# A change to a kernel

A Trainium2 kernel in raw Bass. Each change is traced through the code before it is run; then its result is given, and at the end why.

## The inputs

From the reference program:

~~~python
kernel_name = 'mk_adaln_attn_ffn_d2_seqx_r8_00ec2e'
~~~

The reference program's inputs, by name, type and shape:

~~~text
x: float32 [4, 256, 256]
fside_BxSxS_0: float32 [4, 256, 256]
cond_512: float32 [4, 64]
L0_cond_w: float32 [256]
L0_cond_u: float32 [256]
L0_attn_Wq: float32 [256, 256]
L0_attn_bq: float32 [256]
L0_attn_Wk: float32 [256, 256]
L0_attn_bk: float32 [256]
L0_attn_Wv: float32 [256, 256]
L0_attn_bv: float32 [256]
L0_attn_Wo: float32 [256, 256]
L0_attn_bo: float32 [256]
L0_cond2_w: float32 [256]
L0_cond2_u: float32 [256]
L0_ffn_W1: float32 [1024, 256]
L0_ffn_b1: float32 [1024]
L0_ffn_W2: float32 [256, 1024]
L0_ffn_b2: float32 [256]
L1_cond_w: float32 [256]
L1_cond_u: float32 [256]
L1_attn_Wq: float32 [256, 256]
L1_attn_Wk: float32 [256, 256]
L1_attn_Wv: float32 [256, 256]
L1_attn_Wb: float32 [256, 16]
L1_attn_bb: float32 [16]
L1_attn_Wo: float32 [256, 256]
L1_cond2_w: float32 [256]
L1_cond2_u: float32 [256]
L1_ffn_wg: float32 [256, 8]
L1_ffn_fc1_w: float32 [8, 256, 1024]
L1_ffn_fc1_b: float32 [8, 1024]
L1_ffn_fc2_w: float32 [8, 1024, 256]
L1_ffn_fc2_b: float32 [8, 256]
~~~

## The kernel

This version passes the check below. Parts that the changes do not touch are left out, as marked.

~~~python
from contextlib import ExitStack
import numpy as np
import concourse.bass as bass
from concourse import mybir
F32 = mybir.dt.float32
F32R = mybir.dt.float32r
BF16 = mybir.dt.bfloat16
I32 = mybir.dt.int32
ALU = mybir.AluOpType
ACT = mybir.ActivationFunctionType
AX = mybir.AxisListType
P = 128
B, T, D = 4, 256, 256
N = B * T
CT = D // P
H = 16
HD = D // H
HALF = HD // 2
QT = T // P
VW = HD + 1
NW = 2
NV = 3
GH = 4
NG = H // GH
NGS = (H // GH, 3 * H // GH)
HID = 1024
MT = HID // P
E = 8
CAP = 2 * N // E
TD = 64
NT = N // P
BLK = 32
NB = P // BLK
NS = T // BLK
HQ = 4
Q4 = H // HQ
QP = Q4 // 2
KG = 9
KP = 8
NK = 3
VB = Q4 * HD + Q4
RUNS_Q = ((0, 1), (0, 2), (1, 3), (0, 1))
RUNS_K = ((0, 2), (0, 2), (0, 1), (2, 3))
SROWS = sum(hi - lo for lo, hi in RUNS_Q) * HD
MROWS = SROWS + 2
MASKED = -1e30
NO_KEY = 1e20
TWO_BF16_ONES = float(np.array([0x3F803F80], np.uint32).view(np.float32)[0])
EXP30 = float(np.exp(np.float32(30.0)))
ROUND = 12582912.0
QMAX = 7.0
THRESHOLD = 0.05
SCORE_SCALE = 1.0 / HD ** 0.5
PRODUCTS = ((0, 0), (0, 1), (1, 0))
RINGS = {
    ("proj", 0): ("big", ("act", "dve")), ("proj", 1): ("mid", ("dve",)), ("vproj", None): ("mid", ("act", "dve")),
    ("scores", 0): ("big", ("dve",)), ("scores", 1): ("mid", ("dve",)),
    ("probs", 0): ("big", ("act",)), ("probs", 1): ("mid", ("act",)),
    ("kscores", None): ("mid", ("act",)), ("kdiag", None): ("mid", ("act",)), ("kprobs", None): ("mid", ("act",)),
    ("pv", 0): ("big", ("act",)), ("pv", 1): ("mid", ("act",)),
    ("otr", 0): ("big", ("dve",)), ("otr", 1): ("mid", ("dve",)),
    ("oT", 0): ("big", ("act",)), ("oT", 1): ("mid", ("act",)),
    ("wo", 0): ("big", ("dve",)), ("wo", 1): ("mid", ("dve",)),
    ("fc1", None): ("big", ("act",)), ("fc2", None): ("big", ("act",)),
    ("count", None): ("mid", ("act",)), ("ytok", None): ("mid", ("act",)), ("xtok", None): ("mid", ("act",)), ("dispT", None): ("small", ("dve",)),
    ("up", None): ("duo", ("dve",)), ("down", None): ("rest", ("dve",)),
    ("max", None): ("small", ("act",)), ("kmax", None): ("small", ("act",)),
    ("solve", None): ("small", ("dve",)),
    ("route", None): ("mid", ("dve",)), ("rank", None): ("small", ("dve",)),
    ("slots", None): ("small", ("dve",)), ("gates", None): ("small", ("dve",)),
}
BANKS = {"big": ((0, 1, 2), (3, 4, 5)), "mid": ((0,), (1,), (2,), (3,)), "small": ((6,), (7,)),
         "duo": ((0, 1), (3, 4)), "rest": ((2,), (5,))}
def ring_of(step):
    if (step[0], None) in RINGS:
        return RINGS[step[0], None]
    return RINGS.get((step[0], step[1] if len(step) > 1 else None))
def group_blocks(g):
    return (7,) if g < 2 else ((0, 6), (1, 5), (2, 4))[g // 2 - 1] if g < 8 else (3,)
def group_heads(g):
    return (0, Q4) if g == 8 else (g % 2 * QP, g % 2 * QP + QP)
def later_blocks(g):
    return ((0,), (1, 6), (2, 5), (3, 4))[g // 2]
def score_heads(j):
    t, r = divmod(j, 3)
    return (4 * t, 4 * t + 4) if r == 2 else (4 * t + 2 * r, 4 * t + 2 * r + 2)
def spread(chain, ahead):
    o = []
    for i, unit in enumerate(chain):
        o += [unit] + ahead[i * len(ahead) // len(chain):(i + 1) * len(ahead) // len(chain)]
    return o
def first_layer():
    units = [(0, 2), (1, 0), (0, 3), (1, 1), (2, 0), (2, 1), (1, 2), (3, 0), (2, 2), (1, 3), (3, 1), (2, 3), (3, 2), (3, 3)]
    stream = [("wkv", *units[0])]
    for i, unit in enumerate(units):
        stream += [("wkv", *units[i + 1])] if i + 1 < len(units) else []
        stream += [("back", *unit), ("weigh", *unit)]
    stream = iter(stream)
    order, vector = [], []
    def both(*steps):
        order.extend(steps)
        vector.extend(steps)
    def others(*steps):
        order.extend(steps)
    def vec(*steps):
        vector.extend(steps)
    def recur(n=1):
        for _ in range(n):
            step = next(stream)
            both(step)
            if step[0] == "wkv":
                both(("scale", *step[1:]))
    both(("keys", 0), ("values", 0), ("wkv", 0, 0), ("scale", 0, 0), ("keys", 1), ("back", 0, 0), ("weigh", 0, 0), ("gate", 0, 0))
    both(("values", 1), ("wkv", 0, 1), ("scale", 0, 1), ("back", 0, 1))
    others(("proj", 0, 0))
    vec(("proj", 0, 0))
    both(("largest", 0), ("split", 0, 0), ("weigh", 0, 1), ("gate", 0, 1), ("keys", 2), ("keys", 3), ("values", 2))
    recur(1)
    others(("proj", 0, 1))
    both(("values", 3), ("largest", 1))
    vec(("proj", 0, 1))
    both(("scores", 0, 0, 0), ("limit", 0), ("limit", 1))
    recur(1)
    both(("scores", 0, 0, 1), ("split", 0, 1), ("scores", 0, 0, 2))
    recur(1)
    both(("scores", 0, 0, 3), ("minus", 0, 0), ("max", 0, 0), ("ternary", 0))
    recur(1)
    for b in range(B):
        nxt, third, last = b + 1 < B, b + 2 < B, b - 1
        if third:
            both(("gate", 0, b + 2))
        both(("probs", 0, b, 0))
        if nxt:
            both(("scores", 0, b + 1, 0))
        if b:
            both(("oT", 0, last))
        recur()
        both(("probs", 0, b, 1))
        if nxt:
            both(("scores", 0, b + 1, 1))
        if third:
            others(("proj", 0, b + 2))
        if b:
            others(("wo", 0, last))
        recur()
        if third:
            vec(("proj", 0, b + 2))
        if b:
            vec(("wo", 0, last))
            both(("gate", 1, last))
        else:
            both(("ternary", 1))
        both(("probs", 0, b, 2))
        if nxt:
            both(("scores", 0, b + 1, 2))
        recur()
        both(("probs", 0, b, 3))
        if nxt:
            both(("scores", 0, b + 1, 3), ("minus", 0, b + 1))
        if b:
            others(("fc1", last, 0), ("fc1", last, 1))
        if nxt:
            others(("max", 0, b + 1))
        if third:
            both(("split", 0, b + 2))
        recur()
        recur()
        both(("pv", 0, b))
        if b == 0:
            both(("alpha", 0), ("alpha", 1))
        recur()
        if b:
            others(("fc2", last))
        others(("otr", 0, b))
        recur()
        if b:
            vec(("fc2", last))
        vec(("otr", 0, b))
        if b < B - 1:
            recur()
    last = B - 1
    both(("oT", 0, last))
    recur(2)
    both(("wo", 0, last), ("gate", 1, last))
    others(("fc1", last, 0), ("fc1", last, 1), ("fc2", last))
    for step in stream:
        both(step)
        if step[0] == "wkv":
            both(("scale", *step[1:]))
    vec(("fc2", last))
    both(("quant",))
    return order, vector
def make_order():
    def groups(kind, layer, b):
        n = {"kscores": KG, "kprobs": KP}.get(kind, NGS[layer])
        return [(kind, layer, b, j) for j in range(n)]
    o = first_layer()[0]
    def vproj(b):
        return [("vproj", b, 0), ("vproj", b, 1)]
    def pv(b):
        return [("pv", 1, b, 0), ("pv", 1, b, 1)]
    def otr(b):
        return [[("otr", 1, b, 0)], [("otr", 1, b, 1)]]
    def keys_then_queries(b):
        return [("proj", 1, b, 1), ("split", 1, b, 1), ("proj", 1, b, 0), ("split", 1, b, 0)]
    o += [("requant", 0), ("gate", 2, 0)] + keys_then_queries(0) + [("qload", 0)] + vproj(0) + [("requant", 1), ("gate", 2, 1)]
    o += keys_then_queries(1) + [("qload", 1)] + vproj(1) + [("requant", 2), ("requant", 3), ("gate", 2, 2)]
    o += groups("kscores", 1, 0) + [("kmax", 1, 0)] + groups("scores", 1, 0)[:6] + [("kdiag", 0, 0), ("kdiag", 0, 1), ("den", 0), ("blocks", 0)]
    o += groups("kprobs", 1, 0) + groups("scores", 1, 0)[6:] + [("minus", 1, 0), ("max", 1, 0)]
    o += groups("kscores", 1, 1) + [("kmax", 1, 1)] + keys_then_queries(2)
    o += [("kdiag", 1, 0), ("kdiag", 1, 1), ("den", 1), ("blocks", 1)] + groups("kprobs", 1, 1) + groups("probs", 1, 0) + [("qload", 2)] + vproj(2)
    def one_each(steps):
        return [[step] for step in steps]
    def queries(b):
        return one_each(groups("scores", 1, b)) + [[("minus", 1, b), ("max", 1, b)]]
    def out(b):
        return [[("oT", 1, b)], [("wo", 1, b), ("gate", 3, b)]]
    p1, p2, p3 = (one_each(groups("probs", 1, b)) for b in range(1, B))
    def inverted(b):
        return one_each(groups("kscores", 1, b)) + [[("kmax", 1, b)]], [[("kdiag", b, 0)], [("kdiag", b, 1), ("den", b), ("blocks", b)]]
    (k2, d2), (k3, d3) = inverted(2), inverted(3)
    ahead = [k2 + [[("gate", 2, 3)], [("proj", 1, 3, 1), ("split", 1, 3, 1)]] + d2 + [[("proj", 1, 3, 0), ("split", 1, 3, 0)]] + one_each(vproj(3))
             + queries(1),
             k3 + otr(0) + d3 + p1[:4] + [[("oT", 1, 0)]] + p1[4:8] + out(0)[1:] + p1[8:] + [[("qload", 3)]] + queries(2),
             otr(1) + p2[:4] + [[("oT", 1, 1)]] + p2[4:8] + out(1)[1:] + p2[8:]
             + queries(3),
             otr(2) + p3[:4] + [[("oT", 1, 2)]] + p3[4:8] + out(2)[1:] + p3[8:]]
    for b in range(B):
        solve = [[("inverse", b), ("solve", b, 0, 0), ("solve", b, 0, 1)]]
        for s in range(1, NS):
            solve += [[(kind, b, s - (kind == "update"), half) for half in range(2)] for kind in ("update", "solve")]
        o += sum(spread(solve, ahead[b]), [])
        if b + 2 < B:
            o += groups("kprobs", 1, b + 2)[:6]
        else:
            o += [("route", i) for i in range(B - 1) if b == B - 1] + [("count",)] * (b == B - 1)
        o += pv(b)
        if b + 2 < B:
            o += groups("kprobs", 1, b + 2)[6:]
    last = sum(out(B - 1), [])
    o += [("wfirst", 0, 0), ("otr", 1, B - 1, 0), ("otr", 1, B - 1, 1), ("wsplit", 0, 0), last[0], ("wfirst", 0, 1)] + last[1:]
    o += [("wfirst", 1, 0), ("wsplit", 0, 1), ("route", B - 1)] + [("ytok", i) for i in range(B)] + [("xtok", i) for i in range(B)]
    o += [("wfirst", 1, 1), ("choice", 0), ("choice", 1), ("rank", 0), ("rank", 1), ("onehot", 0), ("slots", 0), ("gather", 0)]
    o += [("wsplit", 1, 0), ("weights",), ("dispT", 0), ("gates", 0), ("up", 0, 0), ("onehot", 1), ("onehot", 2), ("slots", 1), ("gather", 1)]
    o += [("slots", 2), ("gather", 2), ("hsplit", 0, 0), ("up", 0, 1), ("wsplit", 1, 1), ("dispT", 1), ("onehot", 3), ("slots", 3)]
    for e in range(E - 2):
        o += [("hsplit", e, 1), ("wsplit", e + 2, 0), ("up", e + 1, 0), ("dispT", e + 2)]
        more = [("gather", e + 3)] if e + 3 < E else []
        o += more + [("hsplit", e + 1, 0), ("down", e, 0), ("down", e, 1)] + [("onehot", n) for n in range(e + 4, min(E, e + 5))]
        o += [("wsplit", e + 2, 1), ("up", e + 1, 1)] + [("slots", n) for n in range(e + 4, min(E, e + 5))]
    o += [("hsplit", E - 2, 1), ("up", E - 1, 0), ("hsplit", E - 1, 0), ("down", E - 2, 0), ("down", E - 2, 1), ("up", E - 1, 1),
          ("hsplit", E - 1, 1), ("down", E - 1, 0), ("down", E - 1, 1)]
    return o
ORDER = make_order()
def lag(order):
    o, held, solving = [], [], False
    for step in order:
        if step[0] == "den":
            o += held
            held = []
        chain = step[0] in ("inverse", "update", "solve", "den", "blocks")
        if step[0] == "inverse":
            solving = True
        if solving and not chain:
            if step[0:2] == ("gate", 2):
                o.append(step)
                continue
            if step[0] == "minus" or step[0] == "kscores" and step[3] == KG - 1:
                o += held + [step]
                held = []
                continue
# ... lines 272 to 279 left out
        if step[0] in ("update", "solve") and step[-1] == 1 or not solving:
# ... lines 281 to 283 left out
DVE_ORDER = lag(first_layer()[1] + ORDER[len(first_layer()[0]):])
assert all([s for s in DVE_ORDER if s[0] == k] == [s for s in ORDER if s[0] == k]
           for k in ("wkv", "weigh", "gate", "minus", "split"))
assert [s for s in DVE_ORDER if ring_of(s) and ring_of(s)[0] == "big" and "dve" in ring_of(s)[1]] == \
    [s for s in ORDER if ring_of(s) and ring_of(s)[0] == "big" and "dve" in ring_of(s)[1]]
def count_rings():
    seen = {r: 0 for r in BANKS}
    freed = {(r, s, e): 0 for r in BANKS for s in range(len(BANKS[r])) for e in ("act", "dve")}
    last = {}
    out = {}
    for step in ORDER:
# ... lines 295 to 298 left out
        n = seen[ring]
        slot = n % len(BANKS[ring])
        before = {}
        for bank in BANKS[ring][slot]:
            before.update(last.get(bank, {}))
        seen[ring] += 1
        after = {}
# ... lines 306 to 312 left out
USE = count_rings()
NUMBER = {}
for _step in ORDER:
    NUMBER[_step] = sum(1 for s in NUMBER if s[0] == _step[0])
CONSTS = {"ident": P, "tri": P, "ones": P, "cos": T, "sin": CT * T, "masks": 4 * P, "rev": E,
          "trash": 2 * NT}
CONST_W = sum(CONSTS.values())
CONST_AT = {}
# ... lines 321 to 324 left out
COLS = {"w": 4 * CT, "u": 4 * CT, "bq": CT, "bk": CT, "bo": CT, "b1": MT, "b2": CT, "fb1": E * MT}
COL_W = sum(COLS.values())
COL_AT = {}
# ... lines 328 to 331 left out
PARTS_W = 2 * 2 * (CT * HID + MT * D + MT * CAP + CT * CAP)
def program(nc, d):
    with ExitStack() as ctx:
        def sem(name):
            return ctx.enter_context(nc.semaphore(name))
        words = (nc.sbuf_usable_end - nc.sbuf_base) // 4 - 16
        with nc.sbuf_tensor("arena", [P, words], F32) as arena:
            pass
        ctx.enter_context(nc.sbuf_tensor("below_parts", [P, words - PARTS_W], F32))
        psum = ctx.enter_context(nc.psum_tensor("psum", [P, 8, 512], F32))
        top = [0]
        def take(n, at=None):
            if at is None:
                at, top[0] = top[0], top[0] + n
                assert top[0] <= words, (top[0], words)
            return arena[:, at:at + n]
        def v3(ap, a):
            return ap.rearrange("p (a b) -> p a b", a=a)
# ... lines 350 to 356 left out
        QK, KQ, QK_STRICT, KQ_STRICT = range(4)
# ... lines 358 to 365 left out
        G = [v3(take(CT * N), CT) for _ in range(2)]
# ... lines 367 to 387 left out
        otok = v3(take(QT * D), QT)
        oT = v3(take(CT * T), CT)
        mnegs = {k: take(QT * H) for k in ("max", "kmax")}
        mparts = {k: take(QT * H).bitcast(BF16) for k in ("max", "kmax")}
        mT = [take(P // 2).bitcast(BF16) for _ in range(2)]
        rec = take(QT * H)
# ... lines 394 to 419 left out
        def oraw(layer, b):
            return v3(oraw0 if layer == 0 else invT[b % 2], 4)
# ... lines 422 to 436 left out
        def parts_of(name, rows, n):
            return [[ctx.enter_context(nc.sbuf_tensor(f"{name}_{which}_parts{i}", [P, rows, n], F32R))
                     for which in ("first", "second")] for i in range(2)]
# ... lines 440 to 442 left out
        w_parts = [fc1_parts, parts_of("fc2", MT, D)]
        rows_order = [s for s in ORDER if s[0] in ("max", "kmax")]
        tern_flat = take(CT * HID, at=r1 + 4 * (H * T // 2))
        oraw0 = take(QT * H * 32, at=r1 + 5 * (H * T // 2))
# ... lines 447 to 449 left out
        def tern_tmp(i):
            return v3(tern_flat, (CT, MT)[i])
        def tern_junk(i):
            return v3(prob_flat[:, i * CT * HID:(i + 1) * CT * HID], (CT, MT)[i])
        def tern_part(i, k):
            return small[:, 8 + 3 * i + k:9 + 3 * i + k]
        def limit(i, k):
            return small[:, 24 + 2 * i + k:25 + 2 * i + k]
        def x_count(g, b):
            return (g - 1) * B + b + 1
        def stack_of(name, layer, b):
            return b % (NK if layer and name == "k" else 2)
        def stack_count(name, layer, b):
            loads = [(l, i) for l in range(layer + 1) for i in range(B) if (l, i) <= (layer, b) and (l or name != "kq")
                     and stack_of(name, l, i) == stack_of(name, layer, b)]
            return 16 * len(RUNS_Q) * len(loads)
        def row_count(name, layer, b):
            n = b // 2 + 1
            if layer and name == "q":
                n += B // 2
            return 16 * n * (1 if name == "q" else HQ)
        R = {}
        rt_at = [0]
        def ra(n):
            rt_at[0] += n
            return rt[:, rt_at[0] - n:rt_at[0]]
# ... lines 476 to 489 left out
        def big(slot, bank):
            return psum[:, 3 * slot + bank, :]
        def wide(slot):
            return psum[:, 3 * slot:3 * slot + 2, :]
        def bank_of(slot):
            return psum[:, slot, :]
        def one(layer, slot):
            return bank_of(slot) if layer else wide(slot)[:, 0, :]
        def heads_of(layer, slot, j):
            if layer:
                first, last = score_heads(j)
                n = last - first
                return [(n == QP, first, last, bank_of(slot).rearrange("p (h t) -> p h t", h=n))]
            return [(True, j * GH, (j + 1) * GH, wide(slot).rearrange("p a (h t) -> p (a h) t", h=2)),
                    (False, j * GH, (j + 1) * GH, big(slot, 2).rearrange("p (h t) -> p h t", h=GH))]
        def block_cols(slot, heads, most, n):
            at = 0 if n == most else heads * most
            return bank_of(slot)[:, at:at + heads * n].rearrange("p (q n) -> p q n", q=heads)
        def score_cols(slot, g, s):
            first, last = group_heads(g)
            return block_cols(slot, last - first, (group_blocks(g)[-1] + 1) * BLK, (s + 1) * BLK)
        def later_cols(slot, g, s):
            return block_cols(slot, QP, T - (later_blocks(g)[0] + 1) * BLK, T - (s + 1) * BLK)
        def acc(half):
            return psum[:, 4 + half, :].rearrange("p (q i) -> p q i", q=QP)
        def single(slot):
            return psum[:, 6 + slot, :]
# ... lines 517 to 522 left out
        ones_ready = sem("ones_rows_ready")
# ... lines 524 to 536 left out
        parts_ready = [sem(f"{n}_parts_ready") for n in ("q", "k")]
# ... lines 538 to 574 left out
        HALVES = [slice(i * H // 2, (i + 1) * H // 2) for i in range(2)]
        def bt(b):
            return slice(b * T, (b + 1) * T)
        def wait_done(eng, step, by):
            ring, slot, n, before, after = USE[step]
            eng.wait_ge(freed[ring, slot, by], after[by])
        def wait_pe(eng, step):
            eng.wait_ge(written[USE[step][0]], USE[step][2] + 1)
        Z_PER_B = 2 * (NS - 1)
        def z_count(b, s, half):
            return Z_PER_B * b + 2 * (s - 1) + half + 1
        def upd_count(b, s, half):
            return Z_PER_B * b + 2 * s + half + 1
        @block.sync
        def _(sp):
# ... lines 590 to 603 left out
            def load_half(e, i):
                if e >= NW:
                    sp.wait_ge(w_second[i], e - NW + 1)
                sp.dma_start(fcw[e % NW][i], d[("fc1", "fc2")[i]][e]).then_inc(w_loaded[e % NW], 16)
            def load_expert(e):
                for i in range(2):
                    load_half(e, i)
            def load_stack(name, layer, b, i, runs):
                at = stack_of(name, layer, b)
                rows = d["parts"][layer * B + b, i].rearrange("a c (e h) t -> (a c e) h t", h=H)
                r = 0
                for lo, hi in runs:
                    sp.dma_start(stack[name, at][r:r + (hi - lo) * HD, :, :], rows[lo * HD:hi * HD, :, :]
                                 ).then_inc(stacked[name, at], 16)
                    r += (hi - lo) * HD
            for step in ORDER:
                kind = step[0]
                if kind == "split":
                    layer, b = step[1:3]
                    n = layer * B + b
                    of = step[3:] or (1, 0)
                    for o in of:
                        sp.wait_ge(parts_ready[o], n + 1)
                        sp.dma_start(d["parts"][n, 1 - o].rearrange("a c p t -> p a c t"),
                                     part[:, o].rearrange("p a (c t) -> p a c t", c=CT)).then_inc(parts_stored[o], 16)
                    if 1 in of:
                        sp.wait_ge(parts_stored[1], 16 * (n + 1))
                        if layer == 0 and b >= 2:
                            wait_pe(sp, ("probs", 0, b - 2, NGS[0] - 1))
                        elif layer == 1:
                            wait_pe(sp, ("probs", 0, b + 2, NGS[0] - 1) if b < 2 else ("probs", 1, max(0, b - NK), NGS[1] - 1)
                                    if b >= NK else ("fc2", B - 1))
                        load_stack("k", layer, b, 0, RUNS_K)
                        if layer:
# ... lines 638 to 641 left out
                            elif b >= 2:
                                wait_pe(sp, ("kprobs", 1, b - 2, KP - 1))
                            load_stack("kq", layer, b, 0, RUNS_Q)
                    if layer == 0:
                        sp.wait_ge(parts_stored[0], 16 * (n + 1))
                        load_stack("q", layer, b, 1, RUNS_Q)
                elif kind == "qload":
                    b = step[1]
                    sp.wait_ge(parts_stored[0], 16 * (B + b + 1))
                    wait_pe(sp, ("probs", 0, b + 2, NGS[0] - 1) if b < 2 else ("probs", 1, b - 2, NGS[1] - 1))
                    load_stack("q", 1, b, 1, RUNS_Q)
                elif kind in ("max", "kmax"):
                    _, layer, b = step
                    name = "q" if kind == "max" else "kq"
# ... lines 656 to 678 left out
                elif kind == "pv" and step[1] == 1 and step[2] and step[3] == 0:
                    b = step[2]
                    wait_pe(sp, ("probs", 1, b, NGS[1] - 1))
                    if b == B - 1:
                        sp.wait_ge(w_loaded[0], 16)
                    for e, i in (((1, 1),), ((0, 0),), ((0, 1), (1, 0)))[b - 1]:
                        load_half(e, i)
                    if b == B - 1:
                        wait_pe(sp, ("vproj", B - 1, 1))
                        sp.dma_start(b2b, d["fb2"].rearrange("(o e) c -> o e c", o=1).to_broadcast([P, E, D])).then_inc(b2_loaded, 16)
                elif kind in ("ytok", "xtok"):
# ... lines 690 to 701 left out
        def _(pe):
            def acquire(step):
                ring, slot, n, before, after = USE[step]
                for key in before:
                    pe.wait_ge(freed[key], before[key])
                return slot
            def mm(out, lhsT, rhs, start=True, stop=True):
                return nc.tensor.matmul(out, lhsT, rhs, start=start, stop=stop)
            def wrote(step, ins):
                ins.then_inc(written[USE[step][0]], 1)
            count = {}
            for step in ORDER:
                kind = step[0]
                i = count.get(kind, 0)
                count[kind] = i + 1
                if kind == "proj":
                    layer, b = step[1:3]
                    g = 0 if layer == 0 else 2
                    pe.wait_ge(gated, NUMBER["gate", g, b] + 1)
                    if b == 0:
                        pe.wait_ge(loaded[f"att{layer}"], 16 * (5 if layer == 0 else 3))
# ... lines 723 to 731 left out
                        for t in range(QT):
                            for ci in range(CT):
                                tok = b * T + t * P
                                last = mm(big(slot, 2)[:, t * D:(t + 1) * D], y[:, ci, tok:tok + P], wv[:, ci, :],
                                          ci == 0, ci == CT - 1)
                    wrote(step, last)
                elif kind == "vproj":
                    _, b, a = step
                    if b == 0:
                        pe.wait_ge(loaded["wv1"], 32)
                    slot = acquire(step)
                    for s in range(a * NB, (a + 1) * NB):
                        for ci in range(CT):
                            tok = b * T + s * BLK
                            for hh in range(HQ):
                                out = bank_of(slot)[hh * BLK:(hh + 1) * BLK, (s % NB) * VB:(s % NB + 1) * VB]
                                last = mm(out, G[0][:, ci, tok:tok + BLK], wvb[:, ci, hh, :], ci == 0, ci == CT - 1)
                    wrote(step, last)
                elif kind == "kscores":
                    _, layer, b, g = step
                    if g == 0:
                        pe.wait_ge(stacked["kq", b % 2], stack_count("kq", layer, b))
                        pe.wait_ge(stacked["k", stack_of("k", layer, b)], stack_count("k", layer, b))
                    slot = acquire(step)
                    q_, k_ = stack["kq", b % 2], stack["k", stack_of("k", layer, b)]
                    mask = maskb[:, QK_STRICT, :]
                    blocks = group_blocks(g)
                    first, end = group_heads(g)
                    for s in blocks:
                        n = (s + 1) * BLK
                        for q in range(first, end):
                            for hh in range(HQ):
                                h = hh * Q4 + q
                                mm(score_cols(slot, g, s)[hh * BLK:(hh + 1) * BLK, q - first, :], q_[0:SROWS, h, s * BLK:(s + 1) * BLK],
                                   k_[0:SROWS, h, 0:n], s == blocks[0] and q == first, False)
                    for s in blocks:
                        n = (s + 1) * BLK
                        for hh in range(HQ):
                            rows = slice(hh * BLK, (hh + 1) * BLK)
                            last = mm(score_cols(slot, g, s)[rows, :, n - BLK:n], identb[:, rows],
                                      mask[:, rows].unsqueeze(1).to_broadcast([P, end - first, BLK]), False, s == blocks[-1])
                    wrote(step, last)
                elif kind == "kdiag":
                    _, b, a = step
                    pe.wait_ge(mrows["kq", b % 2], row_count("kq", 1, b))
                    if b == 0:
                        pe.wait_ge(ones_ready, NK)
                    slot = acquire(step)
                    q_, k_ = stack["kq", b % 2], stack["k", stack_of("k", 1, b)]
                    mask = maskb[:, KQ_STRICT, :]
                    for m in range(BLK // 2):
                        s, q = divmod(a * BLK // 2 + m, Q4)
                        for hh in range(HQ):
                            h = hh * Q4 + q
                            cols_ = slice(s * BLK, (s + 1) * BLK)
                            mm(bank_of(slot)[hh * BLK:(hh + 1) * BLK, m * BLK:(m + 1) * BLK], k_[0:MROWS, h, cols_],
                               q_[0:MROWS, h, cols_], m == 0, False)
                    for hh in range(HQ):
                        rows = slice(hh * BLK, (hh + 1) * BLK)
                        last = mm(bank_of(slot)[rows, :].rearrange("p (m i) -> p m i", i=BLK), identb[:, rows],
                                  mask[:, rows].unsqueeze(1).to_broadcast([P, BLK // 2, BLK]), False, True)
                    wrote(step, last)
                elif kind == "kprobs":
                    _, layer, b, g = step
                    slot = acquire(step)
                    q_, k_ = stack["kq", b % 2], stack["k", stack_of("k", layer, b)]
                    for s in later_blocks(g):
                        cols_ = later_cols(slot, g, s)
                        for q in range(g % 2 * QP, g % 2 * QP + QP):
                            for hh in range(HQ):
                                h = hh * Q4 + q
                                last = mm(cols_[hh * BLK:(hh + 1) * BLK, q % QP, :],
                                          k_[0:MROWS, h, s * BLK:(s + 1) * BLK], q_[0:MROWS, h, (s + 1) * BLK:T])
                    wrote(step, last)
                elif kind == "scores":
                    _, layer, b, j = step
                    par = b % 2
                    if j == 0:
                        pe.wait_ge(stacked["q", par], stack_count("q", layer, b))
                        pe.wait_ge(stacked["k", stack_of("k", layer, b)], stack_count("k", layer, b))
                        if i == 0:
                            pe.wait_ge(casts_ready, 4)
                    slot = acquire(step)
                    q_, k_ = stack["q", par], stack["k", stack_of("k", layer, b)]
                    mask = maskb[:, QK, :]
                    for late, first, end, out in heads_of(layer, slot, j):
                        rows, n = (slice(P, T), T) if late else (slice(0, P), P)
                        for h in range(first, end):
                            mm(out[:, h - first, :], q_[0:SROWS, h, rows], k_[0:SROWS, h, 0:n], layer == 0 or h == first, False)
                            if layer == 0:
                                last = mm(out[:, h - first, n - P:n], identb, mask, False, True)
                        if layer:
                            last = mm(out[:, :, n - P:n], identb, mask.unsqueeze(1).to_broadcast([P, end - first, P]), False, True)
                    wrote(step, last)
                elif kind in ("max", "kmax"):
                    n = rows_order.index(step)
                    pe.wait_ge(mparts_ready[kind], NUMBER[step] + 1)
                    slot = acquire(step)
                    out = single(slot)[:, 0:P // 2].bitcast(BF16)
                    wrote(step, nc.tensor.transpose(out[0:2 * QT * H, :], mparts[kind], identb))
                elif kind == "probs":
                    _, layer, b, j = step
                    par = b % 2
                    if j == 0:
                        pe.wait_ge(mrows["q", par], row_count("q", layer, b))
                        if b == 0:
                            pe.wait_ge(ones_ready, NK if layer else 2)
                    slot = acquire(step)
                    q_, k_ = stack["q", par], stack["k", stack_of("k", layer, b)]
# ... lines 841 to 850 left out
                elif kind == "pv":
                    layer, b = step[1:3]
                    wait_done(pe, ("probs", layer, b, NGS[layer] - 1), "act")
                    if layer == 0:
                        wait_done(pe, ("proj", 0, b), "dve")
                        val = vflat[b % NV]
                    else:
# ... lines 858 to 866 left out
                    wrote(step, last)
                elif kind == "otr":
                    layer, b = step[1:3]
                    wait_done(pe, ("pv", layer, b, 1) if layer else ("pv", 0, b), "act")
# ... lines 871 to 877 left out
                    wrote(step, last)
                elif kind == "oT":
                    _, layer, b = step
                    wait_done(pe, ("otr", 1, b, 1) if layer else ("otr", 0, b), "dve")
                    slot = acquire(step)
                    out = v3(one(layer, slot), CT)
# ... lines 884 to 888 left out
                elif kind == "wo":
                    _, layer, b = step
                    wait_done(pe, ("oT", layer, b), "act")
                    slot = acquire(step)
                    out = v3(one(layer, slot), CT)
                    for co in range(CT):
                        for ci in range(CT):
                            last = mm(out[:, co, :], wo[:, ci, co * P:(co + 1) * P], oT[:, ci, :],
                                      ci == 0, ci == CT - 1)
                    wrote(step, last)
                elif kind == "fc1":
                    _, b, half = step
                    if i == 0:
                        pe.wait_ge(tern_ready, 2)
                    pe.wait_ge(gated, NUMBER["gate", 1, b] + 1)
                    slot = acquire(step)
                    out = wide(slot).rearrange("p a (m t) -> p (a m) t", m=2)
# ... lines 906 to 920 left out
                elif kind == "update":
                    _, b, s, half = step
                    wait_done(pe, ("solve", b, s, half), "dve")
                    if s == 0:
                        wait_done(pe, ("kprobs", 1, b, KP - 1), "act")
                        if b == 0:
                            pe.wait_ge(pad_ready, 1)
# ... lines 928 to 935 left out
                elif kind == "solve":
                    _, b, s, half = step
                    if s == 0:
                        pe.wait_ge(invT_ready, b + 1)
                        wait_done(pe, ("vproj", b, 1), "act")
                    else:
                        pe.wait_ge(z_ready, z_count(b, s, half))
# ... lines 943 to 951 left out
                elif kind == "route":
                    b = step[1]
                    pe.wait_ge(gated, NUMBER["gate", 3, b] + 1)
                    pe.wait_ge(loaded["att1"], 16 * 4)
                    slot = acquire(step)
# ... lines 957 to 979 left out
                    def earlier(out, rows):
                        mm(out, trib, rows, True, False)
                        for t in range(NT - 1):
                            last = mm(out[:, t + 1:], onesb, rows[:, t:t + 1].to_broadcast([P, NT - 1 - t, E]), False, t == NT - 2)
                        return last
# ... lines 985 to 1049 left out
        def _(act):
            own = [0]
            def step_(ins):
                own[0] += 1
                ins.then_inc(act_own, 1)
            def settle():
                act.wait_ge(act_own, own[0])
            def filled(step):
                wait_pe(act, step)
                return USE[step][1]
            def give_back(step, ins):
                ins.then_inc(freed[USE[step][0], USE[step][1], "act"], 1)
            A = nc.scalar.activation
# ... lines 1063 to 1066 left out
            for step in ORDER:
# ... lines 1068 to 1109 left out
                elif kind == "proj" and step[1] == 0:
# ... lines 1111 to 1113 left out
                    if n:
                        for o in range(2):
                            act.wait_ge(parts_ready[o], n)
                            act.wait_ge(parts_stored[o], 16 * n)
                    for o, bias in ((0, col["bq"]), (1, col["bk"])):
# ... lines 1119 to 1187 left out
                elif kind == "pv":
                    layer, b = step[1:3]
                    slot = filled(step)
                    if layer == 0:
                        if b:
                            wait_pe(act, ("otr", 0, b - 1))
                    else:
                        wait_pe(act, ("solve", b, NS - 1, 1))
# ... lines 1196 to 1236 left out
                elif kind == "fc2":
                    b = step[1]
                    slot = filled(step)
                    if b:
                        wait_pe(act, ("pv", 0, b) if b < B - 1 else ("oT", 0, b))
                    for c in range(CT):
                        ins = A(ffn[b][:, c, :], big(slot, 0)[:, c * T:(c + 1) * T], ACT.Identity,
# ... lines 1244 to 1292 left out
        def _(dve):
            V = nc.vector
            own = [0]
            def st(ins):
                own[0] += 1
                ins.then_inc(dve_own, 1)
            def settle():
                dve.wait_ge(dve_own, own[0])
            def link(ins):
                st(ins)
                settle()
            def filled(step):
                wait_pe(dve, step)
                return USE[step][1]
            def give_back(step, ins):
                ins.then_inc(freed[USE[step][0], USE[step][1], "dve"], 1)
            def after_give_back(step):
                wait_done(dve, step, "dve")
            def r3(name, s=None):
                return v3(R[name] if s is None else R[name][s], NT)
            def e8(ap):
                return ap.unsqueeze(2).to_broadcast([P, NT, E])
# ... lines 1315 to 1330 left out
            for step in DVE_ORDER:
# ... lines 1332 to 1363 left out
                elif kind == "weigh":
# ... lines 1365 to 1377 left out
                    if c == 2:
                        wait_pe(dve, ("proj", 0, b))
                    elif c == 3:
                        wait_pe(dve, ("fc1", b, 1))
# ... lines 1382 to 1411 left out
                elif kind == "split":
# ... lines 1413 to 1419 left out
                    else:
                        of, o = (1, 0), slice(0, 2)
                        wait_done(dve, ("proj", layer, b), "act")
                    link(V.tensor_tensor(qf[:, o], qf[:, o], part[:, o, 0], ALU.subtract))
                    link(V.tensor_copy(part[:, o, 1], qf[:, o]))
                    for i in of:
                        V.tensor_tensor(part[:, i, 2], qf[:, i], part[:, i, 1], ALU.subtract).then_inc(parts_ready[i], 1)
                    for i in of:
                        dve.wait_ge(parts_ready[i], n + 1)
                elif kind == "kscores":
                    _, layer, b, g = step
# ... lines 1431 to 1440 left out
                    if g == 0 and b:
                        wait_pe(dve, ("kmax", 1, b - 1))
                        wait_done(dve, ("kscores", layer, b - 1, KG - 1), "act")
                    link(V.tensor_scalar_min(hi, mneg[:, ss, qs], NO_KEY))
                    link(V.scalar_tensor_tensor(out=lo, in0=mneg[:, ss, qs], scalar=NO_KEY, in1=hi, op0=ALU.min,
                                                op1=ALU.subtract))
                    V.tensor_tensor(nbias.rearrange("p (s q) -> p s q", q=Q4)[:, ss, qs], hi, lo, ALU.add).then_inc(nbias_ready, 1)
                    if g == KG - 1:
                        dve.wait_ge(nbias_ready, NUMBER[step] + 1)
                        V.nop().then_inc(mparts_ready["kmax"], 1)
                elif kind == "scores":
                    _, layer, b, j = step
# ... lines 1453 to 1569 left out
                elif kind == "den":
                    b = step[1]
                    wait_done(dve, ("kscores", 1, b, KG - 1), "act")
                    link(V.tensor_scalar_max(ncc[b], ncc[b], 1e-20))
                    link(V.reciprocal(ncc[b], ncc[b]))
                    link(V.scalar_tensor_tensor(out=ncc[b], in0=ncc[b], scalar=-1.0, in1=beta[b % 2], op0=ALU.mult,
                                                op1=ALU.mult))
                elif kind == "blocks":
                    b = step[1]
                    if b >= 2:
                        dve.wait_ge(inv_ready, b - 1)
                    wait_done(dve, ("kdiag", b, 1), "act")
                    st(V.transpose(cTs[b % 2], ncc[b]))
                    st(V.transpose(blkAs[b % 2].rearrange("p (i j) -> p i j", i=BLK), diag.rearrange("p (n i) -> p i n", i=BLK)))
                    settle()
                    V.nop().then_inc(blocks_ready, 1)
                elif kind == "inverse":
                    b = step[1]
                    dve.wait_ge(inv_ready, b + 1)
                    if b >= 2:
                        wait_pe(dve, ("otr", 1, b - 2, 1))
                    V.transpose(invT[b % 2].rearrange("p (n i) -> p i n", i=BLK),
                                blkX.rearrange("p (i j) -> p i j", i=BLK)).then_inc(invT_ready, 1)
# ... lines 1593 to 1687 left out
                elif kind == "weights":
# ... lines 1689 to 1691 left out
                    for i in range(2):
                        st(V.tensor_tensor(R["gate"][i], R["m"][i], R["rec"], ALU.mult))
                    settle()
                    st(V.tensor_tensor(r3("t1"), r3("oh", 0), e8(R["gate"][0]), ALU.mult))
                    link(V.tensor_tensor(r3("free"), r3("oh", 1), e8(R["gate"][1]), ALU.mult))
                    link(V.tensor_tensor(R["t1"], R["t1"], R["free"], ALU.add))
                    share, half = (R[k].rearrange("p (n s) -> p n s", s=2) for k in ("share", "half"))
# ... lines 1699 to 1743 left out
                elif kind == "down":
                    _, e, s = step
                    slot = filled(step)
                    dve.wait_ge(bias_ready, 2 * e + s + 1)
                    row = eo[e % 2][:, s, :]
                    settle()
                    ins = V.scalar_tensor_tensor(out=row, in0=big(slot, 2)[:, 0:D], scalar=slot_gate[:, 2 * e + s:2 * e + s + 1],
                                                 in1=row, op0=ALU.mult, op1=ALU.add)
                    give_back(step, ins)
        @block.gpsimd
        def _(pool):
            own = [0]
            def link(ins):
                own[0] += 1
                ins.then_inc(pool_own, 1)
                pool.wait_ge(pool_own, own[0])
            RED = bass.bass_isa.ReduceOp
            G_ = nc.gpsimd
            def ones_rows(par):
                two = stack["k", par][SROWS:MROWS, :, :].rearrange("p h t -> p (h t)").bitcast(F32)
                G_.memset(two, TWO_BF16_ONES).then_inc(ones_ready, 1)
                pool.wait_ge(ones_ready, par + 1)
            ones_rows(0)
            ones_rows(1)
            for flat in vflat + [uflat]:
                G_.memset(flat, 1.0).then_inc(aug_ready, 1)
            for step in ORDER:
                kind = step[0]
                if kind == "largest":
                    i = step[1]
                    pool.wait_ge(tern_in, i + 1)
                    G_.partition_all_reduce(small[:, 34 + i:35 + i], small[:, 32 + i:33 + i], P, RED.max
                                            ).then_inc(tern_max, 1)
                    pool.wait_ge(tern_max, i + 1)
                elif kind == "ternary":
                    i = step[1]
                    pool.wait_ge(tern_above, 2 * (i + 1))
                    pool.wait_ge(tern_abs, i + 1)
                    G_.partition_all_reduce(small[:, 16 + 3 * i:19 + 3 * i], small[:, 8 + 3 * i:11 + 3 * i], P, RED.add
                                            ).then_inc(tern_sum, 1)
                    pool.wait_ge(tern_sum, i + 1)
                elif kind == "quant":
                    pool.wait_ge(amax_in, 1)
                    G_.partition_all_reduce(small[:, 65:66], small[:, 64:65], P, RED.max).then_inc(amax_out, 1)
                    pool.wait_ge(amax_out, 1)
                elif kind == "qload" and step[1] == 0:
                    pool.wait_ge(parts_ready[0], B + 1)
                    wait_done(pool, ("fc2", B - 1), "act")
                    pool.wait_ge(gate_ready, NUMBER["weigh", 3, B - 1] + 1)
                    ones_rows(2)
                    G_.memset(ublk, 0.0).then_inc(pad_ready, 1)
                elif kind == "wo" and step[1] == 0 and step[2] == B - 1:
                    wait_pe(pool, step)
                    for w_, n_ in ((wq, "wq1"), (wk, "wk1"), (wo, "wo1")):
                        G_.dma_start(w_, d[n_]).then_inc(loaded["att1"], 16)
                elif kind == "blocks":
                    b = step[1]
                    if b == B - 1:
                        wait_pe(pool, ("vproj", B - 1, 1))
                        G_.dma_start(wgate, d["wg"]).then_inc(loaded["att1"], 16)
                    pool.wait_ge(blocks_ready, b + 1)
                    if b:
                        pool.wait_ge(invT_ready, b)
                    A3 = blkAs[b % 2].rearrange("p (i j) -> p i j", i=BLK)
                    X3 = blkX.rearrange("p (i j) -> p i j", i=BLK)
                    link(G_.tensor_tensor(A3, A3, cTs[b % 2].unsqueeze(2).to_broadcast([P, BLK, BLK]), ALU.mult))
                    link(G_.memset(blkX, 0.0))
                    link(G_.affine_select(out=X3, in_=X3, compare_op=ALU.not_equal, fill=1.0, base=0,
                                          pattern=[[1, BLK], [-1, BLK]], channel_multiplier=0))
                    for k in range(BLK - 1):
                        rows, w = BLK - 1 - k, k + 1
                        tmp = blkT[:, 0:rows * w].rearrange("p (i j) -> p i j", i=rows)
                        link(G_.tensor_tensor(tmp, A3[:, k + 1:BLK, k:k + 1].to_broadcast([P, rows, w]),
                                              X3[:, k:k + 1, 0:w].to_broadcast([P, rows, w]), ALU.mult))
                        ins = G_.tensor_tensor(X3[:, k + 1:BLK, 0:w], X3[:, k + 1:BLK, 0:w], tmp, ALU.add)
                        if k < BLK - 2:
                            link(ins)
                        else:
                            ins.then_inc(inv_ready, 1)
                            pool.wait_ge(inv_ready, b + 1)
                elif kind == "gather":
                    e = step[1]
                    if e == 0:
                        pool.wait_ge(ytok_stored, 16 * B)
                    if e >= 2:
                        wait_pe(pool, ("dispT", e - 2))
                    pool.wait_ge(ids_ready, e + 1)
                    for s in range(2):
                        G_.indirect_dma_start(out=dtok[e % 2][:, s, :], out_offset=None, in_=d["disp"][0:N, :],
                                              in_offset=bass.IndirectOffsetOnAxis(ap=ids[:, 2 * e + s:2 * e + s + 1], axis=0)
                                              ).then_inc(dtok_loaded[e % 2], 16)
                elif kind == "down":
                    _, e, s = step
                    if e == 0 and s == 0:
                        pool.wait_ge(xtok_stored, 16 * B)
                    if e and s == 0:
                        pool.wait_ge(scattered, 16 * 2 * e)
                    wait_done(pool, step, "dve")
                    G_.indirect_dma_start(out=d["out"], out_offset=bass.IndirectOffsetOnAxis(
                        ap=ids[:, 2 * e + s:2 * e + s + 1], axis=0), in_=eo[e % 2][:, s, :], in_offset=None, compute_op=ALU.add
                    ).then_inc(scattered, 16)
def _tables():
# ... lines 1846 to 1857 left out
    out["rev"] = np.tile(E - np.arange(E), (P, 1))
    out["trash"] = E * CAP + np.arange(2 * NT)[None, :] * P + p[:, None]
    return np.concatenate([np.asarray(out[k], np.float32) for k in CONSTS], axis=1)
def _rows(a):
    return np.ascontiguousarray(a.reshape(-1, P, a.shape[-1]).transpose(1, 0, 2))
def _col(a):
    return a.reshape(-1, P).T
def kernel(**inputs):
# ... lines 1866 to 1886 left out
    for name, arr in arrays.items():
        arrays[name] = np.ascontiguousarray(arr)
        d[name] = nc.dram_tensor(name, arr.shape, mybir.dt.from_np(arr.dtype), kind="ExternalInput").ap()
    d["parts"] = nc.dram_tensor("parts", (2 * B, 2, 3, CT, P, T), BF16, kind="Internal").ap()
    d["disp"] = nc.dram_tensor("dispatched", (E * CAP + 2 * N, D), F32, kind="Internal").ap()
    d["eo"] = nc.dram_tensor("expert_rows", (E * CAP, D), F32, kind="Internal").ap()
    d["out"] = nc.dram_tensor("out", (N, D), F32, kind="ExternalOutput").ap()
# ... lines 1894 to 1897 left out
~~~

## The check

Each version is built for the chip and then run in the instruction-level simulator with its race detector on. The run must end, and the outputs must be finite and agree with the reference within bounds. A version can fail by a data race, a semaphore race, a deadlock, NaN or inf, wrong values, a read of memory that it has not written, or a refusal by the build. The simulator fills memory that was never written with NaN and refuses most reads of bytes that still belong to an earlier tile.

## Change 1, to the kernel above

~~~diff
--- before.py
+++ after.py
@@ -201,14 +201,16 @@
         return [("pv", 1, b, 0), ("pv", 1, b, 1)]
     def otr(b):
         return [[("otr", 1, b, 0)], [("otr", 1, b, 1)]]
-    def keys_then_queries(b):
-        return [("proj", 1, b, 1), ("split", 1, b, 1), ("proj", 1, b, 0), ("split", 1, b, 0)]
-    o += [("requant", 0), ("gate", 2, 0)] + keys_then_queries(0) + [("qload", 0)] + vproj(0) + [("requant", 1), ("gate", 2, 1)]
-    o += keys_then_queries(1) + [("qload", 1)] + vproj(1) + [("requant", 2), ("requant", 3), ("gate", 2, 2)]
-    o += groups("kscores", 1, 0) + [("kmax", 1, 0)] + groups("scores", 1, 0)[:6] + [("kdiag", 0, 0), ("kdiag", 0, 1), ("den", 0), ("blocks", 0)]
-    o += groups("kprobs", 1, 0) + groups("scores", 1, 0)[6:] + [("minus", 1, 0), ("max", 1, 0)]
-    o += groups("kscores", 1, 1) + [("kmax", 1, 1)] + keys_then_queries(2)
-    o += [("kdiag", 1, 0), ("kdiag", 1, 1), ("den", 1), ("blocks", 1)] + groups("kprobs", 1, 1) + groups("probs", 1, 0) + [("qload", 2)] + vproj(2)
+    def keys(b):
+        return [("proj", 1, b, 1), ("split", 1, b, 1)]
+    def queries_of(b):
+        return [("proj", 1, b, 0), ("split", 1, b, 0)]
+    o += [("requant", 0), ("gate", 2, 0)] + keys(0) + vproj(0) + [("requant", 1), ("requant", 2), ("requant", 3), ("gate", 2, 1)]
+    o += groups("kscores", 1, 0) + [("kmax", 1, 0)] + keys(1) + [("kdiag", 0, 0), ("kdiag", 0, 1), ("den", 0), ("blocks", 0)]
+    o += queries_of(0) + [("qload", 0)] + groups("kprobs", 1, 0) + queries_of(1) + [("qload", 1)] + vproj(1)
+    o += groups("kscores", 1, 1) + [("kmax", 1, 1), ("gate", 2, 2)] + groups("scores", 1, 0)[:6]
+    o += [("kdiag", 1, 0), ("kdiag", 1, 1), ("den", 1), ("blocks", 1)] + groups("scores", 1, 0)[6:] + [("minus", 1, 0), ("max", 1, 0)]
+    o += keys(2) + groups("kprobs", 1, 1)
     def one_each(steps):
         return [[step] for step in steps]
     def queries(b):
@@ -219,11 +221,12 @@
     def inverted(b):
         return one_each(groups("kscores", 1, b)) + [[("kmax", 1, b)]], [[("kdiag", b, 0)], [("kdiag", b, 1), ("den", b), ("blocks", b)]]
     (k2, d2), (k3, d3) = inverted(2), inverted(3)
-    ahead = [k2 + [[("gate", 2, 3)], [("proj", 1, 3, 1), ("split", 1, 3, 1)]] + d2 + [[("proj", 1, 3, 0), ("split", 1, 3, 0)]] + one_each(vproj(3))
-             + queries(1),
-             k3 + otr(0) + d3 + p1[:4] + [[("oT", 1, 0)]] + p1[4:8] + out(0)[1:] + p1[8:] + [[("qload", 3)]] + queries(2),
-             otr(1) + p2[:4] + [[("oT", 1, 1)]] + p2[4:8] + out(1)[1:] + p2[8:]
-             + queries(3),
+    p0 = one_each(groups("probs", 1, 0))
+    mixed = [unit for pair in zip(k2, p0) for unit in pair] + p0[len(k2):]
+    ahead = [mixed + [[("gate", 2, 3)], keys(3)] + d2 + [queries_of(2), [("qload", 2)]] + one_each(vproj(2)) + [queries_of(3)]
+             + one_each(vproj(3)),
+             queries(1)[:6] + k3 + otr(0) + d3 + queries(1)[6:] + p1[:4] + [[("oT", 1, 0)]] + p1[4:8] + out(0)[1:] + p1[8:] + [[("qload", 3)]],
+             otr(1) + queries(2) + p2[:4] + [[("oT", 1, 1)]] + p2[4:8] + out(1)[1:] + p2[8:] + queries(3),
              otr(2) + p3[:4] + [[("oT", 1, 2)]] + p3[4:8] + out(2)[1:] + p3[8:]]
     for b in range(B):
         solve = [[("inverse", b), ("solve", b, 0, 0), ("solve", b, 0, 1)]]
~~~

### Trace

1. The diff, hunk by hunk.
 - Hunk 1 replaces `keys_then_queries` by `keys` (`proj`/`split` with o=1) and `queries_of` (o=0). It moves `requant` 2 and 3 ahead of `("gate", 2, 1)`. It places `kscores` of batch 0, `kmax`, `kdiag`, `den` and `blocks` before `queries_of(0)` and `("qload", 0)`. It moves `scores(1,0)` after `kscores(1,1)`, and takes the `probs(1,0)` groups, `qload(2)` and `vproj(2)` out of the prefix. Touched: `part[:, o]`, the stacks `q`, `k`, `kq`, the semaphores `parts_ready`, `parts_stored`, `stacked`, `mrows`, `ones_ready`, `pad_ready`, `blocks_ready`, and the ring slots of `mid` and `small`.
 - Hunk 2 interleaves `k2` with `p0`, moves `queries_of(2)`, `qload(2)` and `vproj(2)` into `ahead[0]`, and shifts `queries(1)` and `queries(2)`. Touched: the same stacks, the probability buffers and the `mid` slots.
 - No buffer, shape or operand is new. Only ORDER, and DVE_ORDER through `lag`, change.

2. Stores and loads of the split parts. For o=1 the order is b=0, 1, 2, 3, and for o=0 also 0, 1, 2, 3. Sync waits `parts_ready[o] >= n+1` with n=B+b, so the values are 5, 6, 7, 8 for each o, each reached by its own `split`. `qload(b)` waits `parts_stored[0] >= 16*(B+b+1)`: 80 for b=0, directly after `queries_of(0)`, and 96 for b=1, after `queries_of(1)`. `qload(2)` waits 112 after `queries_of(2)`. Each store precedes its load in sync's program. The o=0 and o=1 halves have separate semaphores, so splitting the pair breaks no count.

3. Stack reuse on sync. Is the key stack of b=3 (slot 3 % 3 = 0) loaded while `probs(1,0)` still needs it, or does sync wait for something later in its own chain? The load waits `("probs", 1, 0, 11)`. `k2` has 9 `kscores` units plus one `kmax`, 10 in all; `p0` has 12. `mixed` is 10 pairs and then the last 2 `probs`, so all 12 precede `keys(3)`. The `kq` load of b=2 waits `kprobs(1,0,7)`, which precedes `keys(2)`; that of b=3 waits `kprobs(1,1,7)`, which is in the prefix. `qload(2)` waits `probs(1,0,11)`, also earlier, and `qload(3)` waits `probs(1,1,11)`, placed after all of `p1`. These waits point backwards, so they hold.

4. Values. `vproj` reads `G[0]` without a `gated` wait of its own. Each `vproj(b)` follows `proj(1,b,1)` on PE, which waits `gated >= NUMBER["gate", 2, b] + 1`. PE executes its waits in program order, so that read stays covered. For b=0, `("gate", 2, 0)` still precedes `keys(0)`.

5. Ring counts and the printed assertions. Layer-1 `proj`, `scores` and `kscores` are on `mid`, so the `big` assertion sees no new order. The gates stay 2,0; 2,1; 2,2; 2,3, and no `gate 3` lies before `("gate", 2, 3)` in `ahead[0]`, so its jump in `lag` overtakes no gate. The body of `lag` and `count_rings` are partly left out, and nothing is concluded from their unseen lines.

6. The Pool program. It walks ORDER too and has work attached to particular steps. `elif kind == "qload" and step[1] == 0:` runs `ones_rows(2)` and `G_.memset(ublk, 0.0).then_inc(pad_ready, 1)`. The prologue runs `ones_rows(0)` and `ones_rows(1)`, which takes `ones_ready` to 2; only the `qload(0)` branch takes it to 3.
 Before the change, `("qload", 0)` came before `kscores(1,0)`, and so before `kdiag` and `blocks` of batch 0. After it, the order is: `keys(0)`, `vproj(0)`, requants, `gate(2,1)`, `kscores(1,0)` 0 to 8, `kmax(1,0)`, `keys(1)`, `kdiag(0,0)`, `kdiag(0,1)`, `den(0)`, `blocks(0)`, `queries_of(0)`, `qload(0)`.
 Does anything before `blocks(0)` need the third increment?

7. PE at `kdiag(0,0)`: `if b == 0: pe.wait_ge(ones_ready, NK)` with NK=3. The count is 2 until Pool reaches `qload(0)`.
 Pool meets `("blocks", 0)` first: `pool.wait_ge(blocks_ready, b + 1)` needs 1. Its only increment is DVE's `V.nop().then_inc(blocks_ready, 1)` in `blocks(0)`, after `wait_done(dve, ("kdiag", 0, 1), "act")`.
 That count comes from ACT giving back the bank of `kdiag(0,1)`, and ACT fills from `kdiag` only after `wait_pe`, so after PE has written it. The ring entry for `kdiag` is `("mid", ("act",))`, which confirms that ACT is the releaser.
 PE cannot write `kdiag(0,0)` or `kdiag(0,1)`, because it stands at `ones_ready >= 3`.

8. Could another path break the cycle? `ones_rows` is called only in the prologue (twice) and in the `qload(0)` branch, all on Pool. The lines of the Pool block are printed in full, and no other Pool branch between them adds to `ones_ready`. `blocks_ready` is incremented in the printed `blocks` branch, with an ACT-dependent wait before it. `lag` can move DVE steps, but it cannot make `kdiag(0,1)` be released before PE has written it. The value 2 never satisfies 3.
 The cycle is closed: Pool `blocks(0)` → DVE `blocks(0)` → ACT `kdiag(0,1)` → PE `kdiag(0,0)` → Pool `qload(0)`, which is behind `blocks(0)` on the same Pool stream.

9. Remaining places, briefly. `pad_ready` is first needed by `update(0,0)`, after `qload(0)` in ORDER, so it adds no second cycle. The second hunk lies beyond the point where PE stops. Hazards there in unprinted waits could matter only to a run that got that far.

10. Weighing. The stack, part and gate moves keep their waits pointing backwards. The moved `qload(0)` carries a Pool side job on which `kdiag(0,0)` depends, and Pool now waits for `kdiag`'s result before doing that job. This occurs on every schedule, and no uncertain later fault comes earlier. The forecast is a deadlock at `kdiag(0,0)` of layer 1.

Verdict before the run: it deadlocks (chance of passing: 3 in 100).

### Result

The version deadlocked.

~~~text
DeadlockException: Deadlock detected!
simulate(): machine quiescent with 9 timeline(s) still parked — deadlock:
  Core 0: PL waits for DVE, DVE waits for ACT, ACT waits for PE, PE waits for PL.
  Core 0: PL is stuck at I-10280 (TensorTensor, kernel.py:1812): blocks_ready (Sem188) is 0 and must be >= 1. DVE I-8805 (EventSemaphore, just before kernel.py:1410) would add 1, but comes 2 instructions after I-8802, where DVE is stuck; 3 more instructions would add to it.
  Core 0: DVE is stuck at I-8802 (StreamTranspose, kernel.py:1585): mid_slot2_freed_by_act (Sem124) is 3 and must be >= 4. ACT I-7178 (Activation, kernel.py:1167) would add 1, but comes 3 instructions after I-7174, where ACT is stuck; 36 more instructions would add to it.
  Core 0: ACT is stuck at I-7174 (EventSemaphore, just before kernel.py:1167): mid_psum_written (Sem112) is 13 and must be >= 14. PE I-1866 (Matmult, kernel.py:712) would add 1, but comes 68 instructions after I-1798, where PE is stuck; 211 more instructions would add to it.
  Core 0: PE is stuck at I-1798 (EventSemaphore, just before kernel.py:712): ones_rows_ready (Sem143) is 2 and must be >= 3. PL I-10415 (Memset, kernel.py:1767) would add 1, but comes 68 instructions after I-10280, where PL is stuck.
  Core 0: SP is stuck at I-170 (DMACopy, kernel.py:630): q_parts_ready (Sem
~~~

## Trying a fix

Steps 6 to 8 of the trace found this: `ones_rows_ready` is 2 where PE needs 3, while PL waits in front of its Memset for `blocks_ready`. As long as PE waits for 3 at `kdiag(0,0)`, the third memset must precede `blocks(0)` on Pool, so its hook and its q-part wait move to the key split. The SP line is cut.

~~~diff
--- before.py
+++ after.py
@@ -1790,6 +1790,6 @@
                     G_.partition_all_reduce(small[:, 65:66], small[:, 64:65], P, RED.max).then_inc(amax_out, 1)
                     pool.wait_ge(amax_out, 1)
-                elif kind == "qload" and step[1] == 0:
-                    pool.wait_ge(parts_ready[0], B + 1)
+                elif kind == "split" and step[1:] == (1, 0, 1):
+                    pool.wait_ge(parts_ready[1], B + 1)
                     wait_done(pool, ("fc2", B - 1), "act")
                     pool.wait_ge(gate_ready, NUMBER["weigh", 3, B - 1] + 1)
~~~

Pool now fills the third pair of ones rows and `ublk` at `("split", 1, 0, 1)`, before `blocks(0)`. `parts_ready[1] >= B + 1` needs only the key split, which precedes `kdiag(0,0)`, so the cycle opens. The other two waits stay. The query split's completion is no longer covered; memory shared with it would race, and the layout is left out. The second hunk has not yet run and could hide another fault, but passing is more likely. Chance of passing: 66 in 100.

The patched version gave wrong values.

~~~text
output 0 (4, 256, 256): relative error 8.498e-02 (under 2e-2 is asked for); farthest at (2, 38, 13): 1.2455837726593018 for 2.763075828552246
~~~

### A second try, on top of the first

The first try cured the deadlock; a second fault of the change now shows: output 0 is off by 8.498e-02, farthest in batch 2. `den` of batch b multiplies by `beta[b % 2]`. `VB = Q4 * HD + Q4` gives each `vproj` product Q4 extra columns per block and row group, likely beta. `d2` holds `("den", 2)`, and hunk 2 puts `vproj(2)` behind it, so `den(2)` likely uses the beta of batch 0. Batches 0, 1 and 3 have `vproj(b)` before their `den`. A repair must put `vproj(2)` after `den(0)` and before `den(2)`. Since `den` waits only for the last `kscores` bank from ACT, the place should also precede `k2`: the end of the prefix, after `keys(2)`. Queries stay delayed.

~~~diff
--- before.py
+++ after.py
@@ -211,5 +211,5 @@
     o += groups("kscores", 1, 1) + [("kmax", 1, 1), ("gate", 2, 2)] + groups("scores", 1, 0)[:6]
     o += [("kdiag", 1, 0), ("kdiag", 1, 1), ("den", 1), ("blocks", 1)] + groups("scores", 1, 0)[6:] + [("minus", 1, 0), ("max", 1, 0)]
-    o += keys(2) + groups("kprobs", 1, 1)
+    o += keys(2) + groups("kprobs", 1, 1) + vproj(2)
     def one_each(steps):
         return [[step] for step in steps]
@@ -224,5 +224,5 @@
     p0 = one_each(groups("probs", 1, 0))
     mixed = [unit for pair in zip(k2, p0) for unit in pair] + p0[len(k2):]
-    ahead = [mixed + [[("gate", 2, 3)], keys(3)] + d2 + [queries_of(2), [("qload", 2)]] + one_each(vproj(2)) + [queries_of(3)]
+    ahead = [mixed + [[("gate", 2, 3)], keys(3)] + d2 + [queries_of(2), [("qload", 2)]] + [queries_of(3)]
              + one_each(vproj(3)),
              queries(1)[:6] + k3 + otr(0) + d3 + queries(1)[6:] + p1[:4] + [[("oT", 1, 0)]] + p1[4:8] + out(0)[1:] + p1[8:] + [[("qload", 3)]],
~~~

`vproj(2)` again precedes `k2` and `den(2)`, and follows `den(0)`, as in the passing order; `("gate", 2, 2)` and `proj(1,2,1)` cover its read of `G[0]`. The step count is unchanged, and `count_rings` derives the `mid` counts anew. It now comes before `probs(1,0)`, so a left-out wait or an overwrite tied to those groups could fail. Batch 2 as the farthest point matches this cause, though the beta write is unseen, so a pass is likely, not certain. Chance of passing: 80 in 100.

The patched version passed the check.

The run confirms the two edits together; the second was not tested without the first, and nothing ran on a chip. They cure both faults. Given up is the late `vproj(2)`; `queries_of(2)` and `qload(2)` stay late. That beta comes from `vproj` was a guess at left-out lines. So was "should also precede `k2`": no run shows that need, and if DVE itself writes beta, a place between `mixed` and `d2` may serve too.

## Why change 1 failed

The rule of the deadlock comes from the code and the message: an increment behind a wait in one stream cannot feed the chain that satisfies that wait. Before the change `("qload", 0)` stood ahead of `kscores(1,0)`, so Pool filled the ones rows of the third stack before it met `blocks(0)`.

The second fault stood in hunk 2, which put `vproj(2)` behind `d2`, and so behind `den(2)`. `den` reads `beta[b % 2]`, a buffer that batches 0 and 2 share. A reused buffer must be refilled for a batch before that batch's first reader; a reader placed earlier takes the previous batch's data, and accesses that are otherwise ordered then give wrong values with no race. That `vproj` fills beta is likely, since its lines are left out; the pass after moving only that step shows that its place was the fault, and fits this reading. Before the change `vproj(2)` was in the prefix, ahead of every step of `k2` and `d2`.

A chip would hang on the first fault too: the cycle is in the program's semaphores, and the Trainium skill's page on debugging hangs lists unsatisfiable semaphore waits as a cause.

The trace in hindsight. Steps 6 to 8 decided the deadlock, and they hold. Recounted: `parts_ready` 5 to 8, `parts_stored` 80, 96 and 112, ten `k2` units and twelve `p0` units, all right.

The second fault lay in the part that step 9 set aside as beyond the stop. Step 1 lists the move of `vproj(2)`, but its list of what hunk 2 touches leaves out `beta`, and step 4 checks what `vproj` reads, the cover of `G[0]`, but not which later steps use its results. Listing `vproj(b)` against `den(b)` for each batch would have shown batch 2 as the odd one.

Step 5 left the bodies of `lag` and `count_rings` open; the build produced a program, so the printed assertions held. The patched version keeps the stack reuse of step 3 and the interleaving of `k2` with `p0`, and the check accepts them there.

To carry over. When a step is moved in an order list that several engines walk, search every engine's branches for work keyed to that step, and check that each increment issued there still precedes any wait in the same stream whose chain needs it. Then check, batch by batch, that each reader of the step's results still comes after it.
